# A change to a kernel

A Trainium2 kernel in raw Bass. Each change is traced through the code before it is run; then its result is given, and at the end why.

## The inputs

From the reference program:

~~~python
kernel_name = 'mk_decoder_postln_d4_seqx_r8_480f0d'
~~~

The reference program's inputs, by name, type and shape:

~~~text
x: float32 [8, 256, 256]
ctx_2048: float32 [8, 64, 256]
mask_BxS2_bk0: bool [8, 64]
L0_attn_W_qkv: float32 [768, 256]
L0_attn_b_qkv: float32 [768]
L0_attn_W_out: float32 [256, 256]
L0_attn_b_out: float32 [256]
L0_xattn_Wq: float32 [256, 256]
L0_xattn_bq: float32 [256]
L0_xattn_Wkv: float32 [256, 512]
L0_xattn_bkv: float32 [512]
L0_xattn_Wp: float32 [256, 256]
L0_xattn_bp: float32 [256]
L0_ffn_w1: float32 [704, 256]
L0_ffn_w2: float32 [704, 256]
L0_ffn_w3: float32 [256, 704]
L1_attn_w_qkv: float32 [5120, 256]
L1_attn_w_o: float32 [256, 2048]
L1_attn_q_norm_w: float32 [128]
L1_attn_q_norm_b: float32 [128]
L1_attn_k_norm_w: float32 [128]
L1_attn_k_norm_b: float32 [128]
L1_xattn_wq: float32 [256, 256]
L1_xattn_bq: float32 [256]
L1_xattn_wkv: float32 [512, 256]
L1_xattn_bkv: float32 [512]
L1_xattn_wp: float32 [256, 256]
L1_xattn_bp: float32 [256]
L1_ffn_w1: float32 [1024, 256]
L1_ffn_g1: float32 [256]
L1_ffn_w2: float32 [1024, 256]
L1_ffn_g2: float32 [256]
L1_ffn_w3: float32 [256, 1024]
L1_ffn_g3: float32 [1024]
L2_attn_Wq: float32 [256, 256]
L2_attn_Wk: float32 [256, 256]
L2_attn_Wv: float32 [256, 256]
L2_attn_Wo: float32 [256, 256]
L2_attn_rms_w: float32 [256]
L2_xattn_Wq: float32 [256, 256]
L2_xattn_Wg: float32 [256, 256]
L2_xattn_bg: float32 [256]
L2_xattn_Wkv: float32 [512, 256]
L2_xattn_Wo: float32 [256, 256]
L2_ffn_gate_w: float32 [1024, 256]
L2_ffn_gate_b: float32 [1024]
L2_ffn_val_w: float32 [1024, 256]
L2_ffn_val_b: float32 [1024]
L2_ffn_out_w: float32 [256, 1024]
L2_ffn_out_b: float32 [256]
L3_attn_Wq: float32 [256, 4096]
L3_attn_Wk: float32 [256, 512]
L3_attn_Wv: float32 [256, 512]
L3_attn_Wo: float32 [4096, 256]
L3_attn_q_norm_w: float32 [128]
L3_attn_k_norm_w: float32 [128]
L3_ffn_w_gate: float32 [1024, 256]
L3_ffn_w_up: float32 [1024, 256]
L3_ffn_w_down: float32 [256, 1024]
~~~

## The kernel

This version passes the check below. Parts that the changes do not touch are left out, as marked.

~~~python
from contextlib import ExitStack
import numpy as np
import concourse.bass as bass
from concourse import mybir
P = 128
SEQS = 8
TOK = 256
TT = TOK // P
DM = 256
KC = DM // P
CTX = 64
HEADS = 16
DH = DM // HEADS
PAD = 32
PCH = HEADS * PAD // P
WIDE = 128
# ... lines 17 to 29 left out
AX = mybir.AxisListType
BLOBS = [
# ... lines 32 to 54 left out
    return sum(columns(s) for _, s in entries)
class Views(dict):
    def __init__(self, tile, entries):
        at = 0
# ... lines 59 to 69 left out
        self.eng, self.own, self.count = eng, own, {}
    def __call__(self, ins, sem=None, free=False):
        sem = self.own if sem is None else sem
# ... lines 73 to 76 left out
class Core:
# ... lines 78 to 82 left out
        self.X = self.sb("X", [P, (SEQS + 2) * TT, DM])
# ... lines 84 to 96 left out
        self.On = self.sb("On", [P, TT, DM])
# ... lines 98 to 102 left out
        self.ps = ctx.enter_context(nc.psum_tensor("ps", [P, 8, 512], F32))
        self.loaded = [ctx.enter_context(nc.semaphore(f"loaded_{name}")) for name, _ in BLOBS]
    def sb(self, name, shape, dt=F32):
        return self.ctx.enter_context(self.nc.sbuf_tensor("s_" + name, shape, dt))
    def bank(self, n, dt=F32):
        b = self.ps[:, n, :]
        return b if dt is F32 else b.bitcast(dt)
class Sublayer:
    def __init__(self, core, n):
        self.core, self.nc = core, core.nc
# ... lines 113 to 125 left out
    def sb(self, name, shape, dt=F32):
        return self.ctx.enter_context(self.nc.sbuf_tensor(f"{self.tag}_{name}", shape, dt))
    def sem(self, *names):
        new = [self.ctx.enter_context(self.nc.semaphore(f"{self.tag}_{name}")) for name in names]
        self.sems += new
        return new
    def clear(self):
        with self.nc.Block() as block:
            @block.gpsimd
            def _(pool):
                numbers = sorted(s.num for s in self.sems)
                first = numbers[0]
                for n, after in zip(numbers, numbers[1:] + [None]):
                    if after != n + 1:
                        pool.sem_clear(range(first, n + 1))
                        first = after
# ... lines 142 to 144 left out
    def pe_turn_x(self, pe, bank=0, t=0):
# ... lines 146 to 152 left out
    def act_xT(self, a, bank=0, t=0):
# ... lines 154 to 167 left out
    def pe_project_on(self, pe, w, bank=1, t=0, tiles=range(TT)):
# ... lines 169 to 179 left out
    def vec_norm(self, v, i, bank, bias=None, apart=False):
# ... lines 181 to 203 left out
    def vec_norm_scale(self, v, at, t=0):
# ... lines 205 to 210 left out
    def vec_add_y(self, v, at, bank, bias, t=0):
# ... lines 212 to 219 left out
            def _(pe):
                self.pe_turn_on(pe)
                self.pe_project_on(pe, w)
            @block.scalar
            def _(a):
                self.act_oT(a)
            @block.vector
            def _(eng):
                v = Counted(eng, self.vec_step)
                self.vec_add_y(v, SEQS, 1, bias)
                self.vec_norm_of(v, SEQS)
            @block.gpsimd
            def _(g):
                self.pool_rstd(g)
# ... lines 234 to 237 left out
            def _(eng):
                self.vec_norm_of(Counted(eng, self.vec_step), SEQS)
            @block.gpsimd
            def _(g):
                self.pool_rstd(g)
# ... lines 243 to 247 left out
def over(ap, n):
    return ap.rearrange("p (o d) -> p o d", o=1).broadcast_to([ap.shape[0], n, ap.shape[1]])
def spread(ap, n):
    return ap.rearrange("p (h o) -> p h o", o=1).broadcast_to([ap.shape[0], ap.shape[1], n])
def project(pe, out, lhs, rhs, n=KC):
    for k in range(n):
        last = pe.matmul(out, lhs(k), rhs(k), start=(k == 0), stop=(k == n - 1))
    return last
def causal_scores(pe, c, bank, q, k, K=slice(0, P)):
# ... lines 257 to 260 left out
        last = pe.matmul(out[:, j * P:(j + 1) * P], c.idb[:], c.causal[:], start=False, stop=True)
# ... lines 262 to 269 left out
    U = SEQS * PAIRS
# ... lines 271 to 288 left out
        qT = S.sb("qT", [P, 2, 2, KC, TOK])
        kT = S.sb("kT", [P, 2, KC, TOK])
        V = S.sb("V", [P, 2, TT, HEADS * PAD])
        OT = S.sb("OT", [P, 2, 4, TOK])
        pr = S.sb("probs", [P, 4, 2, 3 * P])
# ... lines 294 to 301 left out
        halves = side.rearrange("p (j d) -> p j d", j=2)
# ... lines 303 to 366 left out
                    v(e.tensor_tensor(heads_of(V[:, i % 2, j, :])[:, :, 0:DH], heads_of(halves[:, j, :]), heads_of(w["bv"]), ALU.add),
                      side_vec if j == TT - 1 else None, free=True)
# ... lines 369 to 379 left out
            def _(sp):
                prefetch(sp)
# ... lines 382 to 497 left out
            def _(g):
                g.wait_ge(S.loaded, 16)
                for i in range(SEQS):
                    if i:
                        g.wait_ge(side_vec, vec_through(("Y", i - 1)))
                        S.pool_rstd(g, i - 1)
                    g.tensor_tensor(Xb[:], c.X[:, (i + 1) * TT:(i + 2) * TT, :], over(w["bo"], TT), ALU.add).then_inc(xb_ready, 1)
                S.pool_rstd(g, SEQS - 1)
# ... lines 506 to 510 left out
    v(e.tensor_reduce(am, heads_of(x), AX.X, ALU.max, apply_absolute_value=True))
# ... lines 512 to 515 left out
def sublayer_l0_cross(core, n, prefetch):
    nc, c = core.nc, core
    KEYS = SEQS * CTX
    KT = KEYS // P
    ROWS = 4 * DH
    QCH = HEADS * ROWS // P
    PAIRS = TT * HEADS // 2
    U = SEQS * PAIRS
# ... lines 524 to 545 left out
    with Sublayer(core, n) as S:
        w = S.w
        row = S.sb("row", [P, TT, DM])
        kx = c.oT
        tmp = S.sb("tmp", [P, TT, DM])
# ... lines 551 to 554 left out
        kT = S.sb("kT", [P, QCH, KEYS], BF16)
        qT = S.sb("qT", [P, 2, QCH, TOK], BF16)
# ... lines 557 to 562 left out
        sm = S.sb("sums", [P, 2, 2 * HEADS])
# ... lines 564 to 570 left out
        turned = S.sem("turned_0", "turned_1", "turned_2", "turned_3")
        ctxT = c.k["cT"].rearrange("p k b m -> p k (b m)")
        side = c.bank(7)
        halves = side.rearrange("p (j d) -> p j d", j=2)
# ... lines 575 to 635 left out
                v(e.tensor_tensor(row[:], halves, over(w["bq"], TT), ALU.add), side_vec)
# ... lines 637 to 663 left out
        with nc.Block() as block:
            @block.sync
            def _(sp):
                prefetch(sp)
                for p in range(U):
                    sp.wait_ge(exp_ready, p + 1)
                    if p >= 4:
                        sp.wait_ge(o_made, p - 3)
                    sp.dma_start_transpose(out=pT[:, p % 4].rearrange("p x (t q) -> p (x t) q", q=P), in_=flat(pf[:, p % 4])).then_inc(
                        turned[p % 4], 16)
# ... lines 674 to 731 left out
            def _(a):
                def exps(p):
# ... lines 734 to 737 left out
                    for x in range(2):
                        at = j * HEADS + 2 * m + x
# ... lines 740 to 762 left out
            def _(eng):
                v = Counted(eng, S.vec_step)
                def maxima(p):
# ... lines 766 to 768 left out
                    for x in range(2):
                        at = j * HEADS + 2 * m + x
# ... lines 771 to 787 left out
                    v(eng.tensor_tensor(x, c.bank(t)[:, 0:DM], w["bk"], ALU.add))
                    quantize_heads(v, x, am[:, 0:HEADS], ks[:, 0, :], inv[:, 0:HEADS], tmp[:, 0, :])
                    v(eng.tensor_tensor(heads_of(x), heads_of(tmp[:, 0, :]), spread(ks[:, 0, :], DH), ALU.mult), k_rows)
                for f in range(KC):
                    eng.wait_ge(vT_ready, f + 1)
                    a_, s_, i_ = (vsc[:, f, x:x + 1] for x in range(3))
# ... lines 794 to 887 left out
    NS = SEQS
# ... lines 889 to 899 left out
            def _(sp):
                prefetch(sp)
            @block.tensor
            def _(pe):
                mean_pe(pe)
            @block.scalar
            def _(a):
                mean_act(a)
                ternary_act(a)
            @block.vector
            def _(eng):
                v = Counted(eng, S.vec_step)
                mean_vec(v)
                v(eng.tensor_scalar(mean[:, 0:3], mean[:, 0:3], 1e-8, None, ALU.add))
                ternary_vec(v)
# ... lines 915 to 952 left out
            def _(a):
                S.act_xT(a)
                for s in range(NS):
                    for m in range(FCH):
                        g = FCH * s + m
                        a.wait_ge(gates_made, g + 1)
                        if g >= 2:
                            a.wait_ge(h_ready, g - 1)
                        a.activation(sg[0:rows[m], g % 2, :], c.bank(2 + g % 4)[0:rows[m], 0:TOK],
                                     ACT.Sigmoid).then_inc(sig_ready, 1)
                    if s + 1 < NS:
                        S.act_xT(a, t=s + 1)
# ... lines 965 to 999 left out
            def _(g):
                for t in range(NS):
                    S.pool_rstd(g, t)
        S.clear()
def sublayer_ternary_ffn(core, n, prefetch, kind):
# ... lines 1005 to 1014 left out
    with Sublayer(core, n) as S:
# ... lines 1016 to 1032 left out
        if norms:
            xs = S.sb("xs", [P, DM])
# ... lines 1035 to 1041 left out
        (sums_ready, sums_made, inv_ready, part_ready, w_ready, xi_ready, xi_turned, xiT_ready, gu_made, silu_ready, gu_used,
         hscale_ready, hround_ready, hiT_ready, y_tile, xscale_ready, xround_ready) = S.sem(
            "sums_ready", "sums_made", "inv_ready", "part_ready", "w_ready", "xi_ready", "xi_turned", "xiT_ready", "gu_made",
            "silu_ready", "gu_used", "hscale_ready", "hround_ready", "hiT_ready", "y_tile", "xscale_ready", "xround_ready")
        last_sums_ready, rows_done = S.sem("last_sums_ready", "rows_done")
        last_stage = kind == "L3F"
        if norms:
            ln_ready, xsum_ready, xmean_ready, xrr_ready, hsum_ready, hmean_ready, hrr_ready = S.sem(
                "ln_ready", "xsum_ready", "xmean_ready", "xrr_ready", "hsum_ready", "hmean_ready", "hrr_ready")
        if biases:
            pre_ready, = S.sem("pre_ready")
        if hadamard:
            u_ready, u_turned, uT_ready, had_made = S.sem("u_ready", "u_turned", "uT_ready", "had_made")
        hq_turned = S.sem("hq_turned_0", "hq_turned_1")
# ... lines 1056 to 1061 left out
        with nc.Block() as block:
# ... lines 1063 to 1142 left out
            def _(a):
                def square_input(t):
                    if t:
                        a.wait_ge(xsum_ready, t)
                    a.activation(xs[:], row(t), ACT.Square, accum_out=ss[:, t, 0:1]).then_inc(xsum_ready, 1)
                def silu(t, hf):
# ... lines 1149 to 1152 left out
                    else:
# ... lines 1154 to 1156 left out
                        a.activation(gt[:, g % 2, :], c.bank(1 + 2 * (g % 2)), ACT.Silu,
                                     scale=f[:, t, 0:1]).then_inc(silu_ready, 1)
# ... lines 1159 to 1166 left out
                def round_hidden(t):
# ... lines 1168 to 1174 left out
                    a.activation(hq[:, t % 2, :], x, ACT.Copy, scale=rq[:, t, 2:3]).then_inc(hround_ready, 1)
                def prepare(m):
                    a.wait_ge(inv_ready, 1)
                    if norms:
                        a.activation(parts[m], parts[m], ACT.Tanh, scale=inv[:, m:m + 1]).then_inc(part_ready, 1)
                    elif m == 1:
                        a.activation(parts[1], parts[1], ACT.Identity, bias=c.magic[:, 0:1], scale=inv[:, 1:2]).then_inc(part_ready, 1)
                    elif m == 2:
                        a.activation(parts[2], parts[2], ACT.Identity, bias=c.magic[:, 0:1], scale=inv[:, 2:3]).then_inc(part_ready, 1)
# ... lines 1184 to 1191 left out
                if norms:
                    a.wait_ge(inv_ready, 1)
                    a.activation(lnp[:, 0:3], mean[:, 0:3], ACT.Ln, bias=c.ones[:, 0:1]).then_inc(ln_ready, 1)
                    a.activation(lnm[:, 0:3], mean[:, 0:3], ACT.Ln, bias=c.ones[:, 0:1], scale=-1.0).then_inc(ln_ready, 1)
# ... lines 1196 to 1233 left out
            def _(eng):
# ... lines 1235 to 1352 left out
                def norm(t):
                    eng.wait_ge(S.rstd_ready, t + 1)
                    v(eng.tensor_scalar(row(t), c.R[:, t % 2, :], c.mv[:, t % 2, 0:1], c.rs[:, t % 2:t % 2 + 1],
                                        ALU.subtract, ALU.mult), rows_done)
                eng.wait_ge(S.loaded, 16)
                v(eng.tensor_reduce(tot[:, 0:1], parts[0], AX.X, ALU.add, apply_absolute_value=True), sums_ready, free=True)
# ... lines 1359 to 1370 left out
                if norms:
                    eng.wait_ge(ln_ready, 2)
                    v(eng.tensor_tensor(wsc[:, 0:3], lnp[:, 0:3], lnm[:, 0:3], ALU.subtract))
# ... lines 1374 to 1415 left out
        S.clear()
def sublayer_l1_cross(core, n, prefetch):
    nc, c = core.nc, core
    HC = HEADS // KC
    PAIRS = HEADS // 2
    VW = 2 * DH + 2
    U = TT * KC
    NS = SEQS
    with Sublayer(core, n) as S:
        w = S.w
        tmp = S.sb("tmp", [P, TT, DM])
        wqT = S.sb("wqT", [P, KC, DM])
        wpT = S.sb("wpT", [P, KC, DM])
# ... lines 1429 to 1438 stand in the diff
        xs, os_ = (S.sb(x, [P, 2, TT]) for x in ("xscale", "oscale"))
        xn, on = (S.sb(x, [P, TT, DM], I16) for x in ("xn", "on"))
        bqs = S.sb("bqs", [P, KC])
        Ob = S.sb("Ob", [P, TT, DM])
        Xb = c.Xc
        mx = S.sb("mx", [P, U, HC])
        ri = S.sb("ri", [P, PAIRS, 2])
        (w_ready, w_turned, w_taken, ctx_ready, kv_made, xq_ready, q_made, q_ready, kd_ready, vd_ready, scores_made, diff_ready,
         exp_ready, turned, turned_ready, o_made, o_read, x_scaled, x_rounded, o_scaled, o_rounded, xb_ready, bqs_ready) = S.sem(
# ... lines 1448 to 1453 stand in the diff
            v(e.tensor_scalar(sc[:], am[:], 1.0 / 127.0, 1e-8, ALU.mult, ALU.max))
            v(e.reciprocal(inv[:], sc[:]))
            for k in range(TT):
                v(e.tensor_scalar(tmp[:, k, :], x[:, k, :], inv[:, k:k + 1], MAGIC, ALU.mult, ALU.add), free=k == 0)
            for k in range(TT):
                v(e.tensor_scalar(out[:, k, :], tmp[:, k, :], MAGIC, sc[:, k:k + 1], ALU.subtract, ALU.mult), sem, free=k == 0)
        def row_scales(v, out, x, sem):
            e = v.eng
            v(e.tensor_reduce(am[:], x, AX.X, ALU.max, apply_absolute_value=True))
            v(e.tensor_scalar(out[:, 0, :], am[:], 1.0 / 127.0, 1e-8, ALU.mult, ALU.max))
            v(e.reciprocal(out[:, 1, :], out[:, 0, :]), sem, free=True)
        def act_quantize(a, out, x, whole, scales, rounded, first, ready):
            for k in range(TT):
                a.activation(whole[:, k, :], x[:, k, :], ACT.Copy, scale=scales[:, 1, k:k + 1]).then_inc(rounded, 1)
            for k in range(TT):
# ... lines 1469 to 1476 stand in the diff
            a.wait_ge(o_scaled, i + 1)
            if i:
                a.wait_ge(S.oT_made, i)
            act_quantize(a, c.On, Ob[:], on, os_, o_rounded, TT * i, S.on_ready)
        def pe_turn_xq(pe, t=0):
            pe.wait_ge(xq_ready, TT * (t + 1))
# ... lines 1483 to 1485 left out
            for k in range(KC):
                for j in range(TT):
                    last = pe.transpose(xt[:, k, j * P:(j + 1) * P], Xq[:, j, k * P:(k + 1) * P], c.k["ident"])
            last.then_inc(S.xT_made, 1)
        def pe_q(pe, t=0):
            pe.wait_ge(S.xT_ready, t + 1)
            for ch in range(KC):
                last = project(pe, c.bank(0)[:, ch * TOK:(ch + 1) * TOK], lambda k: wqT[:, k, ch * P:(ch + 1) * P],
                               lambda k: c.XT[:, k, :])
            last.then_inc(q_made, 1)
        def act_q(a, b, t=0):
            a.wait_ge(q_made, t + 1)
            for ch in range(KC):
                a.activation(qT[:, b, ch, :], c.bank(0)[:, ch * TOK:(ch + 1) * TOK], ACT.Identity, bias=bqs[:, ch:ch + 1],
# ... lines 1500 to 1506 stand in the diff
        with nc.Block() as block:
            @block.sync
            def _(sp):
                prefetch(sp)
            @block.vector
# ... lines 1512 to 1539 stand in the diff
                for ch in range(KC):
# ... lines 1541 to 1552 stand in the diff
                        pe.wait_ge(w_taken, t - 1)
# ... lines 1554 to 1600 stand in the diff
                    pe.wait_ge(turned_ready, u + 1)
                    if b and u % U == 0:
                        pe.wait_ge(vd_ready, b)
# ... lines 1604 to 1615 left out
                    if i:
                        pe.wait_ge(S.y_read, i)
                    S.pe_project_on(pe, wpT, 7, i)
# ... lines 1619 to 1626 stand in the diff
                        values(u - 2)
                    if r == 0 and b + 1 < NS:
                        pe_turn_xq(pe, b)
# ... lines 1630 to 1636 left out
            def _(a):
                def take(u):
                    a.wait_ge(turned, u + 1)
                    if u >= 2:
                        a.wait_ge(o_made, u - 1)
                    a.copy(pT[:, u % 2, :], c.bank(3)).then_inc(turned_ready, 1)
                act_xq(a, 1, 0)
                for u in range((NS + 2) * U):
# ... lines 1645 to 1651 stand in the diff
                        if b:
                            a.wait_ge(q_made, b)
                        S.act_xT(a, t=b)
# ... lines 1655 to 1658 left out
                    if r == 3 and b + 2 < NS:
                        act_xq(a, b + 2, b + 1)
# ... lines 1661 to 1663 left out
                        S.act_oT(a, 6, b - 1)
            @block.vector
            def _(eng):
                v = Counted(eng, S.vec_step)
                def differences(u):
# ... lines 1669 to 1677 stand in the diff
                    if b:
                        eng.wait_ge(o_rounded, TT * b)
                        eng.wait_ge(S.on_ready, TT * b)
                    for j in range(TT):
                        o = c.bank(1 + j)[:, 0:PAIRS * VW].rearrange("p (g c) -> p g c", g=PAIRS)
                        v(eng.reciprocal(ri[:], o[:, :, 2 * DH:]))
                        v(eng.tensor_tensor(Ob[:, j, :].rearrange("p (g u d) -> p g u d", u=2, d=DH),
                                            o[:, :, 0:2 * DH].rearrange("p g (u d) -> p g u d", u=2),
                                            ri[:].rearrange("p g (u o) -> p g u o", o=1).broadcast_to([P, PAIRS, 2, DH]),
                                            ALU.mult), o_read if j else None)
                    row_scales(v, os_, Ob[:], o_scaled)
                def residual(i):
                    eng.wait_ge(S.y_made, i + 1)
# ... lines 1691 to 1697 stand in the diff
                        differences(u)
                    if r == 0 and b >= 3:
# ... lines 1700 to 1704 left out
                    if r == 3 and b + 2 < NS:
                        eng.wait_ge(xq_ready, TT * (b + 1))
                        row_scales(v, xs, c.X[:, (b + 3) * TT:(b + 4) * TT, :], x_scaled)
            @block.gpsimd
            def _(g):
                for b in range(NS + 2):
                    if b + 1 < NS:
                        if b:
                            g.wait_ge(scores_made, U * b)
                            g.wait_ge(o_made, U * b)
                        pool_keys_values(g, (b + 1) % 2, b + 1)
                    if b >= 2:
                        if b > 2:
                            g.wait_ge(S.y_read, b - 2)
                        g.tensor_tensor(Xb[:], c.X[:, (b - 1) * TT:b * TT, :], over(w["bp"], TT), ALU.add).then_inc(xb_ready, 1)
                        S.pool_rstd(g, b - 2)
        S.clear()
def sublayer_grouped_attn(core, n, prefetch, kind):
# ... lines 1723 to 1725 left out
    KV, REP = 4, H // 4
    NG = H // 4
    HALF = WIDE // 2
    U = SEQS * H
# ... lines 1730 to 1742 left out
    before = {(i, g): tasks[k - 1][1:] if k else None for k, (_, i, g) in enumerate(tasks)}
# ... lines 1744 to 1763 left out
    with Sublayer(core, n) as S:
        w = S.w
        G1 = S.sb("G1", [P, 2, TT, WIDE])
        G2 = S.sb("G2", [P, 2, TT, WIDE])
        GB = S.sb("GB", [P, 2, TT, WIDE]) if gated else None
# ... lines 1769 to 1782 left out
        qT = S.sb("qT", [P, 2, 4, TOK])
        kT = S.sb("kT", [P, 2, KV, TOK])
        V = S.sb("V", [P, 2, TT, KV * WIDE])
        if gated:
            at = width(BLOBS[n + 1][1])
            GT = c.region[(n + 1) % 2][:, at:at + H * TOK].rearrange("p (h t) -> p h t", h=H)
        OT = S.sb("OT", [P, 4, TOK])
        pr = S.sb("probs", [P, 4, 3 * P])
        prT = S.sb("probsT", [P, 2, 3 * P])
        nmx, sm, ri = (S.sb(x, [P, H, TT]) for x in ("negmax", "sums", "rsums"))
        (v_made, v_ready, rows_made, sq_ready, stat_ready, pow_ready, nmr_ready, normed,
         rot_ready, side_made, side_taken, scores_made, max_ready, exp_ready, probs_ready, probs_turned, probsT_ready,
         o_made, o_used, part_made, part_added) = S.sem(
# ... lines 1796 to 1805 left out
        def pe_rows(pe, i, g, j):
# ... lines 1807 to 1815 left out
            project(pe, c.bank(j), lambda k: XT(i)[:, k, j * P:(j + 1) * P], lambda k: wt[:, k, :]).then_inc(
# ... lines 1817 to 1839 left out
        def act_side(a, x):
# ... lines 1841 to 1847 left out
            else:
                if i:
                    a.wait_ge(o_used, (i - 1) * H + g + 2)
                a.activation(GT[:, g:g + 2, :].rearrange("p h t -> p (h t)"), c.bank(2), ACT.Tanh, scale=0.5).then_inc(side_taken, 1)
# ... lines 1852 to 1861 left out
        def act_norm(a, i, g, j):
# ... lines 1863 to 1866 left out
            for s in range(4):
                last = a.activation(qn[:, j, s * P:(s + 1) * P], c.bank(j)[:, s * P:(s + 1) * P], ACT.Identity,
                                    scale=rstd[:, j, 4 * slot(g) + s:4 * slot(g) + s + 1], bias=nmr[:, j, s:s + 1])
# ... lines 1870 to 1925 left out
        with nc.Block() as block:
            @block.sync
            def _(sp):
                prefetch(sp)
            @block.tensor
            def _(pe):
                def scores(u):
                    i, h = u // H, u % H
                    g, s = h // 4 + 1, h % 4
                    if s % 2 == 0:
                        pe.wait_ge(side_taken, side_order["half", i, g, s // 2] + 1)
                    if u >= 2:
                        pe.wait_ge(max_ready, u - 1)
                    bank = c.bank(4 + u % 2)
                    pe.matmul(bank[:, 0:P], qT[:, g % 2, s, 0:P], kT[:, i % 2, h // REP, 0:P], start=True, stop=True)
                    pe.matmul(bank[:, P:3 * P], qT[:, g % 2, s, P:TOK], kT[:, i % 2, h // REP, :], start=True,
                              stop=True).then_inc(scores_made, 1)
                def turn(u):
# ... lines 1944 to 1946 left out
                    turn_probs(pe, c.bank(6), pr[:, u % 4, :], c.k["ident"]).then_inc(probs_turned, 1)
# ... lines 1948 to 1984 left out
            def _(a):
                def exps(u):
# ... lines 1987 to 1990 left out
                    for j in range(TT):
                        cols = slice(0, P) if j == 0 else slice(P, 3 * P)
                        last = a.activation(pr[:, u % 4, cols], ms[:, u % 2, cols], ACT.Exp, bias=nmx[:, h, j:j + 1],
                                            scale=-1.0, accum_out=sm[:, h, j:j + 1])
                    last.then_inc(exp_ready, 1)
# ... lines 1996 to 2025 left out
            def _(eng):
                v = Counted(eng, S.vec_step)
                def maxima(u):
# ... lines 2029 to 2032 left out
                    eng.wait_ge(scores_made, u + 1)
                    if u >= 2:
                        eng.wait_ge(exp_ready, u - 1)
                    s = c.bank(4 + u % 2)
                    for j in range(TT):
                        cols = slice(0, P) if j == 0 else slice(P, 3 * P)
                        last = eng.tensor_tensor_reduce(
                            out=ms[:, u % 2, cols], in0=s[:, cols], in1=hidden[:, P - j * P:2 * P],
                            scale=-1.0 if gated else nrs[:, j, 4 + h:5 + h], scalar=3e38, op0=ALU.add, op1=ALU.min,
# ... lines 2042 to 2045 left out
                def normalize(u):
                    eng.wait_ge(exp_ready, u + 1)
# ... lines 2048 to 2113 left out
            def _(p):
                for s in STEPS:
                    for i, g, j in stats_after.get(s - (not gated), []):
                        pool_pow(p, i, g, j)
                    if s >= H and (s - 6) % H == 0 and s - 6 <= U:
                        S.pool_rstd(p, (s - 6) // H - 1)
        S.clear()
def sublayer_l2_attn(core, n, prefetch):
    nc, c = core.nc, core
    HALF = DH // 2
    U = HEADS // 2
    NS = SEQS
    with Sublayer(core, n) as S:
# ... lines 2127 to 2131 left out
        qT = S.sb("qT", [P, 2, 2, PCH, TOK])
# ... lines 2133 to 2155 left out
        def vec_rotate(v, m, j, t=0):
# ... lines 2157 to 2160 left out
            sw, s_, x_ = heads_of(t2[:]), heads_of(sin), heads_of(x)
# ... lines 2162 to 2178 left out
            g.tensor_tensor(heads_of(kr[:]), heads_of(rp[:, 1, 0, :]), spread(w["kd"], PAD), ALU.mult).then_inc(decayed, 1)
        def pe_piece(pe, x, t=0):
# ... lines 2181 to 2187 left out
            for ch in range(2 if x < 4 else PCH):
                for j in range(TT if x < 4 else 1):
                    src = rp[:, x // 2, j, (x % 2 * 2 + ch) * P:(x % 2 * 2 + ch + 1) * P] if x < 4 else qr[:, ch * P:(ch + 1) * P]
                    at = ch * TOK + j * P if x < 4 else ch * P
# ... lines 2192 to 2228 left out
        def vec_sum(v, at, t=0):
# ... lines 2230 to 2236 left out
            def _(sp):
                prefetch(sp)
            @block.vector
            def _(eng):
                v = Counted(eng, S.vec_step)
                v(eng.memset(rp[:], 0.0))
                eng.wait_ge(S.loaded, 16)
                for m, j in ((0, 0), (1, 0), (0, 1), (1, 1)):
                    vec_rotate(v, m, j)
                for k in range(PCH):
                    v(eng.tensor_scalar(w["wo"][:, k, :], w["wo"][:, k, :], w["rms"][:, k:k + 1], None, ALU.mult))
                v(eng.memset(OT[:], 0.0))
                v(eng.memset(sq[:], 0.0))
                vec_kv(v)
            @block.gpsimd
            def _(g):
                g.memset(V[:], 0.0).then_inc(v_ready, 1)
                pool_decay(g)
            @block.tensor
            def _(pe):
                pe.wait_ge(S.loaded, 16)
                pe_turn_rows(pe, 0)
                for j in range(TT):
                    pe_qk(pe, j)
                pe_v(pe)
                for x in range(5):
                    pe_piece(pe, x)
                pe.wait_ge(v_ready, TT + 1)
                pe_kv(pe, 0)
            @block.scalar
            def _(a):
                S.act_xT(a)
                a.wait_ge(v_ready, 1)
                act_v(a, 0)
                for x in range(5):
                    act_piece(a, 0, x)
        S.clear()
        with nc.Block() as block:
            @block.tensor
            def _(pe):
# ... lines 2277 to 2279 left out
                def scores(p):
# ... lines 2281 to 2285 left out
                    for x in range(2):
                        for j in range(TT):
                            t = slice(j * P, (j + 1) * P)
                            for u in (2 * p, 2 * p + 1):
                                at, chunks = heads(u)
# ... lines 2291 to 2294 left out
                def values(p):
# ... lines 2296 to 2307 left out
                    for x, ch in enumerate(chunks):
                        for j in range(TT):
                            for u in (2 * p, 2 * p + 1):
                                at, _ = heads(u)
# ... lines 2312 to 2370 left out
            def _(eng):
                v = Counted(eng, S.vec_step)
                def decay(u):
# ... lines 2374 to 2377 left out
                    for x in range(2):
                        s_ = c.bank(4 + u % 2)[:, x * TOK:(x + 1) * TOK].rearrange("p (j t) -> p j t", j=TT)
# ... lines 2380 to 2398 left out
            def _(g):
                for b in range(NS):
                    pool_squares(g, b, 2 * b)
                    pool_rs(g, b)
                    pool_decay(g, b)
                    S.pool_rstd(g, b)
# ... lines 2405 to 2407 left out
            def _(pe):
                for j in range(TT):
                    pe_y(pe, j)
                pe_squares(pe)
            @block.vector
            def _(eng):
                v = Counted(eng, S.vec_step)
                vec_variance(v)
                vec_sum(v, SEQS)
                S.vec_norm_of(v, SEQS)
            @block.gpsimd
            def _(g):
                pool_squares(g, 0, 0)
                pool_rs(g)
                S.pool_rstd(g)
        S.clear()
def sublayer_l2_cross(core, n, prefetch):
    nc, c = core.nc, core
    HC = HEADS // KC
    CW = P + HC
    NS = SEQS
    with Sublayer(core, n) as S:
# ... lines 2430 to 2433 left out
        KV = S.sb("KV", [P, 2, KC, CW])
# ... lines 2435 to 2444 left out
            def _(sp):
                prefetch(sp)
# ... lines 2447 to 2463 left out
            def _(a):
                for m in range(SEQS // 2):
                    a.wait_ge(k_min, m + 1)
                    a.activation(ke[:, m], km[:, m], ACT.Exp).then_inc(k_exp, 1)
# ... lines 2468 to 2527 left out
            def _(a):
                for s in range(NS + 3):
                    if s >= 3:
                        S.act_oT(a, 5, s - 3)
                    t = s - 1
                    if 0 <= t < NS:
                        a.wait_ge(q_min, t + 1)
                        a.activation(qe[:], qm[:], ACT.Exp).then_inc(q_exp, 1)
                        a.wait_ge(g_sum, t + 1)
                        a.activation(gt[:, t % 2], gt[:, t % 2], ACT.Tanh, scale=0.5).then_inc(g_ready, 1)
                    if s < NS:
                        S.act_xT(a, t=s)
# ... lines 2540 to 2582 left out
            def _(g):
                for s in range(NS + 3):
                    if s < NS:
                        if s:
                            g.wait_ge(S.xT_made, s)
                        g.tensor_copy(c.Xc[:], c.X[:, bass.ds((s + 1) * TT, TT), :]).then_inc(S.x_copied, 1)
                        if s >= 2:
                            g.wait_ge(o_made, s - 1)
                        g.tensor_copy(KV[:, s % 2].rearrange("p f d -> p (f d)"),
                                      KVall[:, s].rearrange("p f d -> p (f d)")).then_inc(kv_copied, 1)
                    if s >= 3:
                        S.pool_rstd(g, s - 3)
# ... lines 2595 to 2597 left out
    NS = SEQS
# ... lines 2599 to 2606 left out
        pr = S.sb("pr", [P, TT, CTX])
        pT = S.sb("pT", [CTX, TT, P])
        nmx, sm, ri = (S.sb(x, [P, 2, TT]) for x in ("negmax", "sums", "rsums"))
        ci_ready, scores_made, max_ready, exp_ready, turned, turned_ready = S.sem(
            "ci_ready", "scores_made", "max_ready", "exp_ready", "turned", "turned_ready")
        with nc.Block() as block:
            @block.sync
            def _(sp):
                prefetch(sp)
                sp.wait_ge(S.loaded, 16)
            @block.vector
            def _(eng):
                v = Counted(eng, S.vec_step)
                v(eng.tensor_copy(mk[:], c.mask[:].bitcast(U8)))
                v(eng.tensor_scalar(mn[:], mk[:], -NEG, NEG, ALU.mult, ALU.add))
                v(eng.tensor_reduce(valid[:], heads_of(mk[:], SEQS), AX.X, ALU.max))
                v(eng.tensor_scalar(mk[:], mk[:], float(DM) ** -0.5, None, ALU.mult))
# ... lines 2624 to 2727 left out
        core = Core(nc, ctx)
        x_loaded = ctx.enter_context(nc.semaphore("x_loaded"))
        made = ctx.enter_context(nc.semaphore("made"))
        core.x_rest = ctx.enter_context(nc.semaphore("x_rest"))
        core.stored = ctx.enter_context(nc.semaphore("stored"))
        core.out = out.rearrange("b (t p) d -> p (b t) d", p=P)
# ... lines 2734 to 2739 left out
            def _(sp):
                rows = x.rearrange("b (t p) d -> p (b t) d", p=P)
                sp.dma_start(core.const[:], const).then_inc(x_loaded, 16)
                sp.dma_start(core.X[:, TT:2 * TT, :], rows[:, 0:TT, :]).then_inc(x_loaded, 16)
                load(sp, START)
                sp.dma_start(core.X[:, 2 * TT:(SEQS + 1) * TT, :], rows[:, TT:, :]).then_inc(core.x_rest, 16)
                sp.dma_start(core.mask[:], mask).then_inc(core.x_rest, 16)
                sp.wait_ge(x_loaded, 32)
                if START:
                    sp.wait_ge(core.x_rest, 32)
            @block.gpsimd
            def _(g):
                g.memset(core.ones[:], 1.0)
                g.memset(core.mhalf[:], -0.5)
                g.memset(core.magic[:], MAGIC)
                g.memset(core.X[:, 0:TT, :], 0.0)
                g.memset(core.X[:, (SEQS + 1) * TT:, :], 0.0)
            @block.vector
            def _(v):
                v.wait_ge(x_loaded, 32)
                v.tensor_copy(core.idb[:], core.k["ident"])
                v.tensor_copy(core.idh[:], core.k["ident"])
                v.tensor_copy(core.causal[:], core.k["causal"])
# ... lines 2763 to 2767 left out
            def _(sp):
                if STOP < len(SUBLAYERS):
                    for i in range(SEQS):
                        store(core, sp, i)
                sp.wait_ge(core.stored, 16 * SEQS)
# ... lines 2773 to 2782 left out
def _layout(a):
# ... lines 2784 to 2796 left out
    halves = np.concatenate([np.arange(0, WIDE, 2), np.arange(1, WIDE, 2)])
# ... lines 2798 to 2805 left out
    W = a["L1_attn_w_qkv"].T
# ... lines 2807 to 2877 left out
~~~

## The check

Each version is built for the chip and then run in the instruction-level simulator with its race detector on. The run must end, and the outputs must be finite and agree with the reference within bounds. A version can fail by a data race, a semaphore race, a deadlock, NaN or inf, wrong values, a read of memory that it has not written, or a refusal by the build. The simulator fills memory that was never written with NaN and refuses most reads of bytes that still belong to an earlier tile. The race detector takes semaphore waits and drains, with what follows from them, as order. Queue order serves between TensorE's matmuls and transposes, except in the row-tile case below; on another engine it does not order a compute instruction's write after an earlier compute instruction's read, whatever the distance. It also counts as data races, when nothing orders them, two engines on one PSUM bank and 32-partition quadrant, reads included; two matmuls from different row tiles of one tiling mode into one bank and quadrant; and two Pool instructions in which different Q7 cores both read or both write the same 16 partitions, the cores being counted from each operand's start partition. A wait on an engine's compute instruction covers its earlier compute instructions. Most reads of SBUF or PSUM bytes last written under another tensor's name are refused, padding included.

## Change 1, to the kernel above

~~~diff
--- before.py
+++ after.py
@@ -1429,10 +1429,11 @@
         ctx2 = S.sb("ctx2", [P, KC, SEQS, 2, CTX])
         kT = S.sb("kT", [P, KC, SEQS + 1, CTX])
         Vall = S.sb("Vall", [P, SEQS + 1, PAIRS, VW])
-        kd = S.sb("kd", [P, 2, KC, HC, CTX])
+        kd = S.sb("kd", [P, 2, KC, 2, CTX])
+        halves = S.sb("halves", [P, 2])
         Vd = S.sb("Vd", [P, 2, PAIRS, VW])
         qT = S.sb("qT", [P, 2, KC, TOK])
-        pr = S.sb("pr", [P, 2, HC * CTX])
+        pr = S.sb("pr", [P, 4, HC * CTX])
         pT = S.sb("pT", [P, 2, HC * CTX])
         Xq = S.sb("Xq", [P, TT, DM])
         am, sc, inv = (S.sb(x, [P, TT]) for x in ("am", "sc", "inv"))
@@ -1448,6 +1449,9 @@
             "w_ready", "w_turned", "w_taken", "ctx_ready", "kv_made", "xq_ready", "q_made", "q_ready", "kd_ready", "vd_ready",
             "scores_made", "diff_ready", "exp_ready", "turned", "turned_ready", "o_made", "o_read", "x_scaled", "x_rounded", "o_scaled",
             "o_rounded", "xb_ready", "bqs_ready")
+        x0_scaled, x1_scaled, kt_ready, ones_ready, v_biased, v_masked = S.sem("x0_scaled", "x1_scaled", "kt_ready", "ones_ready",
+                                                                              "v_biased", "v_masked")
+        biased = (tmp, Ob)
         def quantize_rows(v, out, x, sem):
             e = v.eng
             v(e.tensor_reduce(am[:], x, AX.X, ALU.max, apply_absolute_value=True))
@@ -1469,8 +1473,8 @@
                 a.wait_ge(rounded, first + k + 1)
                 a.activation(out[:, k, :], whole[:, k, :], ACT.Copy, scale=scales[:, 0, k:k + 1]).then_inc(ready, 1)
         def act_xq(a, seq, i):
-            a.wait_ge(x_scaled, i + 1)
             if i:
+                a.wait_ge(x_scaled, i)
                 a.wait_ge(S.xT_made, i)
             act_quantize(a, Xq, c.X[:, (seq + 1) * TT:(seq + 2) * TT, :], xn, xs, x_rounded, TT * i, xq_ready)
         def act_on(a, i):
@@ -1500,7 +1504,7 @@
                              scale=DH ** -0.5).then_inc(q_ready, 1)
         def pool_keys_values(g, b, at):
             for ch in range(KC):
-                last = g.tensor_tensor(kd[:, b, ch], over(kT[:, ch, at, :], HC), spread(w["hm"], CTX), ALU.mult)
+                last = g.tensor_tensor(kd[:, b, ch], over(kT[:, ch, at, :], 2), spread(halves[:], CTX), ALU.mult)
             last.then_inc(kd_ready, 1)
             g.tensor_copy(Vd[:, b].rearrange("p g c -> p (g c)"), Vall[:, at].rearrange("p g c -> p (g c)")).then_inc(vd_ready, 1)
         rows = [w["wq"][:, t:t + 1, :] for t in range(KC)] + [w["wp"][:, t:t + 1, :] for t in range(KC)]
@@ -1512,28 +1516,28 @@
             def _(eng):
                 v = Counted(eng, S.vec_step)
                 eng.wait_ge(S.loaded, 16)
+                row_scales(v, xs, c.X[:, TT:2 * TT, :], x0_scaled)
                 quantize_rows(v, w["wq"], w["wq"], w_ready)
                 quantize_rows(v, w["wp"], w["wp"], w_ready)
+                v(eng.tensor_scalar(bqs[:], w["bq"], DH ** -0.5, None, ALU.mult), bqs_ready, free=True)
+                v(eng.tensor_reduce(halves[:], w["hm"].rearrange("p (h u) -> p u h", u=2), AX.X, ALU.add))
                 v(eng.memset(kT[:, :, SEQS, :], 0.0), free=True)
+                eng.wait_ge(kv_made, 1)
+                for ch in range(KC):
+                    v(eng.tensor_scalar(kT[:, ch, 0:SEQS, :], c.bank(ch).rearrange("p (s m) -> p s m", s=SEQS),
+                                        w["bk"][:, ch:ch + 1], None, ALU.add), kt_ready, free=True)
                 v(eng.memset(Vall[:, SEQS], 0.0), free=True)
                 for u in range(2):
                     v(eng.tensor_scalar(Vall[:, 0:SEQS, :, 2 * DH + u], c.ones[:, 0:SEQS * PAIRS].rearrange("p (s g) -> p s g", s=SEQS),
-                                        w["um"][:, u:u + 1], None, ALU.mult), free=True)
-                eng.wait_ge(kv_made, 1)
-                for ch in range(KC):
-                    v(eng.tensor_scalar(kT[:, ch, 0:SEQS, :], c.bank(ch).rearrange("p (s m) -> p s m", s=SEQS),
-                                        w["bk"][:, ch:ch + 1], None, ALU.add))
-                for s_ in range(SEQS):
-                    eng.wait_ge(kv_made, 2 + s_ // 2)
-                    t_ = tmp[:, s_ % 2, :]
-                    v(eng.tensor_tensor(t_, c.bank(2 + s_ // 2)[:, (s_ % 2) * DM:(s_ % 2 + 1) * DM], w["bv"], ALU.add))
-                    for u in range(2):
-                        v(eng.tensor_scalar(Vall[:, s_, :, u * DH:(u + 1) * DH],
-                                            t_.rearrange("p (g u d) -> p g u d", u=2, d=DH)[:, :, u, :], w["um"][:, u:u + 1], None,
-                                            ALU.mult))
-                v(eng.memset(c.On[:], 0.0))
-                v(eng.tensor_scalar(bqs[:], w["bq"], DH ** -0.5, None, ALU.mult), bqs_ready, free=True)
-                row_scales(v, xs, c.X[:, TT:2 * TT, :], x_scaled)
+                                        w["um"][:, u:u + 1], None, ALU.mult), ones_ready, free=True)
+                eng.wait_ge(xq_ready, TT)
+                row_scales(v, xs, c.X[:, 2 * TT:3 * TT, :], x1_scaled)
+                for p in range(SEQS // 2):
+                    eng.wait_ge(kv_made, 2 + p)
+                    if p >= 2:
+                        eng.wait_ge(v_masked, 2 * (p - 1))
+                    v(eng.tensor_tensor(biased[p % 2][:], c.bank(2 + p).rearrange("p (s d) -> p s d", s=2), over(w["bv"], 2),
+                                        ALU.add), v_biased)
             @block.tensor
             def _(pe):
                 pe.wait_ge(S.loaded, 16)
@@ -1541,12 +1545,6 @@
                     last = project(pe, c.bank(ch), lambda k: w["wk"][:, k, ch * P:(ch + 1) * P],
                                    lambda k: c.k["cT"][:, k].rearrange("p s m -> p (s m)"))
                 last.then_inc(kv_made, 1)
-                pe.wait_ge(ctx_ready, 2)
-                for s_ in range(SEQS):
-                    last = project(pe, c.bank(2 + s_ // 2)[:, (s_ % 2) * DM:(s_ % 2 + 1) * DM],
-                                   lambda k: ctx2[:, k, s_].rearrange("p r m -> p (r m)"), lambda k: w["wv"][:, k, :])
-                    if s_ % 2:
-                        last.then_inc(kv_made, 1)
                 pe.wait_ge(w_ready, 4)
                 for t, row in enumerate(rows):
                     if t >= 2:
@@ -1554,47 +1552,73 @@
                     for k in range(KC):
                         last = pe.transpose(c.bank(6 + t % 2)[:, k * P:(k + 1) * P], row[:, 0, k * P:(k + 1) * P], c.k["ident"])
                     last.then_inc(w_turned, 1)
+                pe.wait_ge(kt_ready, KC)
                 pe_turn_xq(pe)
+                pe.wait_ge(ctx_ready, 2)
+                def context_values(p):
+                    for s_ in range(2 * p, 2 * p + 2):
+                        last = project(pe, c.bank(2 + p)[:, (s_ % 2) * DM:(s_ % 2 + 1) * DM],
+                                       lambda k: ctx2[:, k, s_].rearrange("p r m -> p (r m)"), lambda k: w["wv"][:, k, :])
+                    last.then_inc(kv_made, 1)
+                context_values(0)
                 pe.wait_ge(w_taken, KC)
                 pe_q(pe)
+                for p in range(1, SEQS // 2):
+                    context_values(p)
             @block.scalar
             def _(a):
+                a.wait_ge(x0_scaled, 1)
+                act_xq(a, 0, 0)
                 for t in range(len(rows)):
                     a.wait_ge(w_turned, t + 1)
                     out = (wqT if t < KC else wpT)[:, :, (t % KC) * P:(t % KC + 1) * P]
                     a.copy(out, c.bank(6 + t % 2)[:, 0:KC * P].rearrange("p (k t) -> p k t", k=KC)).then_inc(w_taken, 1)
-                act_xq(a, 0, 0)
                 S.act_xT(a)
+                def mask_values(p):
+                    a.wait_ge(v_biased, p + 1)
+                    for u in range(2):
+                        a.activation(Vall[:, 2 * p:2 * p + 2].rearrange("p s g c -> p (s g) c")[:, :, u * DH:(u + 1) * DH],
+                                     biased[p % 2][:].rearrange("p t (g u d) -> p (t g) u d", u=2, d=DH)[:, :, u, :], ACT.Copy,
+                                     scale=w["um"][:, u:u + 1]).then_inc(v_masked, 1)
+                mask_values(0)
                 a.wait_ge(bqs_ready, 1)
                 act_q(a, 0)
+                for p in range(1, SEQS // 2):
+                    mask_values(p)
             @block.gpsimd
             def _(g):
                 for u in range(2):
                     g.tensor_copy(ctx2[:, :, :, u, :], c.k["cT"]).then_inc(ctx_ready, 1)
-        S.clear()
-        with nc.Block() as block:
-            @block.gpsimd
-            def _(g):
+                g.memset(c.On[:], 0.0)
+                g.wait_ge(kt_ready, KC)
+                g.wait_ge(ones_ready, 2)
+                g.wait_ge(v_masked, 2)
                 pool_keys_values(g, 0, 0)
         S.clear()
         with nc.Block() as block:
             @block.tensor
             def _(pe):
-                def scores(u):
-                    b, j, ch = u // U, u // KC % TT, u % KC
-                    if b and u % U == 0:
+                def scores(p):
+                    b, j = p // TT, p % TT
+                    if b and j == 0:
                         pe.wait_ge(q_ready, KC * b)
                         pe.wait_ge(kd_ready, b)
-                    if u >= 2:
-                        pe.wait_ge(diff_ready, u - 1)
-                    pe.matmul(c.bank(4 + u % 2), qT[:, b % 2, ch, j * P:(j + 1) * P], kd[:, b % 2, ch].rearrange("p h m -> p (h m)"),
-                              start=True, stop=True).then_inc(scores_made, 1)
+                    if p:
+                        pe.wait_ge(diff_ready, KC * p)
+                    for s_ in range(4):
+                        for ch in range(KC):
+                            g = (s_ + 2 * ch) % 4
+                            r = slice(2 * DH * g, 2 * DH * (g + 1))
+                            last = pe.matmul(c.bank(4 + ch)[:, g * P:(g + 1) * P], qT[r, b % 2, ch, j * P:(j + 1) * P],
+                                             kd[r, b % 2, ch].rearrange("p u m -> p (u m)"), start=True, stop=True)
+                            if s_ == 3:
+                                last.then_inc(scores_made, 1)
                 def turn(u):
                     pe.wait_ge(exp_ready, u + 1)
                     if u:
                         pe.wait_ge(turned_ready, u)
                     for g in range(4):
-                        last = pe.transpose(c.bank(3)[:, g * P:(g + 1) * P], pr[:, u % 2, g * P:(g + 1) * P], c.k["ident"])
+                        last = pe.transpose(c.bank(3)[:, g * P:(g + 1) * P], pr[:, u % 4, g * P:(g + 1) * P], c.k["ident"])
                     last.then_inc(turned, 1)
                 def values(u):
                     b, j, ch = u // U, u // KC % TT, u % KC
@@ -1619,8 +1643,8 @@
                 scores(0)
                 for u in range((NS + 2) * U):
                     b, r = u // U, u % U
-                    if u + 1 < NS * U:
-                        scores(u + 1)
+                    if u % 2 and u + 1 < NS * U:
+                        scores((u + 1) // KC)
                     if 1 <= u <= NS * U:
                         turn(u - 1)
                     if 2 <= u < NS * U + 2:
@@ -1645,7 +1669,7 @@
                     b, r = u // U, u % U
                     if u < NS * U:
                         a.wait_ge(diff_ready, u + 1)
-                        a.activation(pr[:, u % 2, :], pr[:, u % 2, :], ACT.Exp).then_inc(exp_ready, 1)
+                        a.activation(pr[:, u % 4, :], pr[:, u % 4, :], ACT.Exp).then_inc(exp_ready, 1)
                     if 1 <= u <= NS * U:
                         take(u - 1)
                     if r == 0 and b + 1 < NS:
@@ -1669,9 +1693,9 @@
                     eng.wait_ge(scores_made, u + 1)
                     s_ = c.bank(4 + u % 2).rearrange("p (h m) -> p h m", h=HC)
                     v(eng.tensor_reduce(mx[:, u % U, :], s_, AX.X, ALU.max))
-                    if u >= 2:
-                        eng.wait_ge(turned, u - 1)
-                    v(eng.tensor_tensor(pr[:, u % 2, :].rearrange("p (h m) -> p h m", h=HC), s_, spread(mx[:, u % U, :], CTX),
+                    if u >= 4:
+                        eng.wait_ge(turned, u - 3)
+                    v(eng.tensor_tensor(pr[:, u % 4, :].rearrange("p (h m) -> p h m", h=HC), s_, spread(mx[:, u % U, :], CTX),
                                         ALU.subtract), diff_ready, free=True)
                 def outputs(b):
                     eng.wait_ge(o_made, U * (b + 1))
@@ -1691,7 +1715,6 @@
                     eng.wait_ge(xb_ready, i + 1)
                     v(eng.tensor_tensor(c.R[:], Xb[:], c.bank(7).rearrange("p (j d) -> p j d", j=TT), ALU.add), S.y_read)
                     S.vec_norm_stats(v)
-                row_scales(v, xs, c.X[:, 2 * TT:3 * TT, :], x_scaled)
                 for u in range((NS + 2) * U + 1):
                     b, r = u // U, u % U
                     if u < NS * U:
~~~

### Trace

1. Hunks in order.
- Buffers: `kd` shrinks its fourth dimension from HC=8 to 2; `halves` [P, 2] is new; `pr` grows from 2 to 4 slots.
- Semaphores: six new ones. `biased = (tmp, Ob)` reuses two tiles.
- `act_xq`: the wait on `x_scaled` now applies only for i>0 and takes the value i.
- `pool_keys_values`: multiplies two copies of kT by `halves`.
- Setup block, vector: row scales of x0 come first, then weights, `bqs`, `halves`, kT, ones columns, row scales of x1, and four biased pairs.
- Setup block, PE: the V projections move into `context_values(p)`, banks 2 to 5.
- Setup block, scalar: gains `mask_values`. Pool: gains the `c.On` memset and the first `pool_keys_values`; the separate block is gone.
- Steady block: `scores(p)` writes banks 4 and 5 with 32-row matmuls, `pr` is indexed by u % 4, and the leading `row_scales` is removed.

2. Are the values of `kd` right? HC = 16/2 = 8, and a head has 16 partitions. Partition p of a chunk belongs to head p//16. If `hm` is the one-hot head mask that the old code multiplied by, `w["hm"].rearrange("p (h u) -> p u h", u=2)` reduced over h gives 1 at the parity of that head. Rows 32g..32g+31 hold heads 2g and 2g+1. The product lands in columns g*128 + u*64 + m, which is head 2g+u, the same column as in the old layout (h m). The arithmetic matches; each contraction has only its 32 useful rows.

3. Who writes `halves` before Pool reads it? The vector reduce precedes the kT writes, which increment `kt_ready`. Pool does `g.wait_ge(kt_ready, KC)`, and a wait on an engine's compute instruction covers its earlier compute ones. The memset of `kT[:, :, SEQS, :]` is covered too. The copy into `Vd` reads `Vall[:, 0]`: the ones columns are behind `ones_ready` 2, the masked values behind `v_masked` 2. All of its bytes have a writer.

4. Biased tiles. Trip p=0 writes tmp from bank 2 after `kv_made` 2; p=1 writes Ob after 3; p=2 rewrites tmp after `v_masked` 2, which is both reads of p=0; p=3 rewrites Ob after 4. Scalar reads tmp after `v_biased` 1, and so on. The merge "p t (g u d) -> p (t g) u d" has t step 256 and g step 32 with 8 g's, so it is regular. The output step in Vall is VW=34 per pair and 8*34 per sequence, also regular. Scalar's writes and vector's ones columns are disjoint.

5. Setup PSUM. Banks 0 and 1 hold the key product. The vector reads them and increments `kt_ready`; the next PE write into bank 0 comes behind `pe.wait_ge(kt_ready, KC)`. Banks 2 to 5 are each filled once and read after `kv_made` 2+p. Banks 6 and 7 are used for weight turns with `w_taken`. The exact bank of `pe_turn_xq` is left out, but the first step of the V products does not begin until after it in PE order.

6. Can setup deadlock? Vector waits `xq_ready` TT; scalar needs `x0_scaled` 1 and `x_rounded`, both made by earlier work. Scalar then waits `w_turned`, from PE after `w_ready` 4, which vector issues before its `xq_ready` wait. `mask_values(0)` needs pair 0, whose `context_values(0)` comes before `pe_q`. `q_made` needs only `xT_ready` and `w_taken`, done earlier. No cycle appears.

7. x scales across blocks. The x1 scales overwrite `xs` only after `xq_ready` TT, so scalar is done with the x0 scales. In the steady block `act_xq(a, 1, 0)` has no wait on `x_scaled`, and the block boundary orders it. At b=0, r=3 vector makes `x_scaled` 1; `act_xq(a, 2, 1)` waits for 1. The last is b=5: value 6 and i=6. Counts agree.

8. Steady counts. U=4, TT=2, KC=2. `scores(0)` runs first; at u=1 `scores(1)` waits `diff_ready` 2, made by differences 0 and 1 from `scores_made` 1 and 2. At u=3 `scores(2)` waits 4 and needs q and kd of b=1, as before. The last call is at u=29: scores(15), waiting 30, which differences(29) supplies. `pr` slot 0 is reused at u=4 after `turned` 1, the turn of u=0. No deadlock shows.

9. Now the matmuls inside `scores(p)`. The loop gives g = (s_ + 2*ch) % 4:
- s_=0: rows 0:32 to bank 4 columns 0:128; rows 64:96 to bank 5 columns 256:384.
- s_=1: rows 32:64 to bank 4 columns 128:256; rows 96:128 to bank 5 columns 384:512.
- s_=2: rows 64:96 to bank 4; rows 0:32 to bank 5.
- s_=3: rows 96:128 to bank 4; rows 32:64 to bank 5.

Each has 128 stationary columns, so it writes all four quadrants. Does anything order the first write of bank 4 (row tile 0) against the third instruction (row tile 32)? The only waits, on `q_ready` and `kd_ready` and `if p: pe.wait_ge(diff_ready, KC * p)`, are ahead of the whole group, and they are absent for p=0. The lone instruction between them goes to bank 5 from row tile 64 and supplies no wait.

10. Do disjoint columns save it? The Trainium skill's PSUM page says that two TensorE writes from different row tiles of one tiling mode into one bank and quadrant raise a collision. Its rule is by bank and quadrant, not address, and the check says queue order does not serve across row tiles. All eight matmuls have the same 32-row, 128-column shape, hence one mode. The alternation by `ch` keeps neighbours in separate banks, but four row tiles still write each bank. This pair is unordered in scores(0) and again in every later call.

11. A side effect: `scores_made` is incremented only by the s_=3 matmuls, from row tiles 96 and 32. The check lets a wait on a compute instruction cover an engine's earlier compute instructions, so the vector read itself adds nothing worse. The finding stays with the PE writes.

12. Weighing. Setup reorderings, `halves`, the masking pipeline and the semaphore counts close. The unordered writes of bank 4 by row tiles 0 and 32 in scores(0) exist on every schedule, with values otherwise right. The forecast is a data race reported as a PSUM bank conflict between row tiles.

Verdict before the run: it fails with a data race (chance of passing: 8 in 100).

### Result

The version failed with a data race.

~~~text
PsumBankConflict: PSUM bank conflict (core 0): PE WRITE(ps) and the earlier PE WRITE(ps) both use PSUM bank 4, partitions 0-31, and nothing orders them: the earlier instruction is PE instruction #5306 and engine PE is only synchronized with PE instructions through #5305. PSUM collision: two Tensor Engine matmuls from different row tiles (stationary operands at SBUF partitions 0 and 32, tiling mode 32x128) write the same PSUM bank quadrant (partitions 0-127 and 0-127) without ordering. The PE array runs different row tiles of one tiling mode concurrently; on trn2 this is NRT error 1004 (PSUM_COLLISION) at 4 or more fp32 columns per matmul and silently wrong sums at 1-2 columns.
Prior Instruction I-17977 :  PE Matmult out=[dt.float32@ps_set+2048:[[4096, 128], [1, 128]]] in=[dt.float32@L1X_kd_set:[[512, 32], [1, 128]], dt.float32@L1X_qT_set:[[1024, 32], [1, 128]]] start_tensor_calc=True stop_tensor_calc=True tile_size=(32, 128) tile_position=(0, 0) 
Current Instruction I-17979 :  PE Matmult out=[dt.float32@ps_set+2176:[[4096, 128], [1, 128]]] in=[dt.float32@L1X_kd_set+16384:[[512, 32], [1, 128]], dt.float32@L1X_qT_set+32768:[[1024, 32], [1, 128]]] start_tensor_calc=True stop_tensor_calc=True tile_size=(32, 128) tile_position=(32, 0) 
~~~

## Trying a fix

Steps 9 and 10 found it: #5306, row tile 0, and I-17979, row tile 32, write bank 4 unordered, since #5305 is the last PE instruction waited for. Two score banks hold four row tiles, so each step of `s_` needs a completion wait.

~~~diff
--- before.py
+++ after.py
@@ -1452,4 +1452,5 @@
         x0_scaled, x1_scaled, kt_ready, ones_ready, v_biased, v_masked = S.sem("x0_scaled", "x1_scaled", "kt_ready", "ones_ready",
                                                                               "v_biased", "v_masked")
+        tiles_made, = S.sem("tiles_made")
         biased = (tmp, Ob)
         def quantize_rows(v, out, x, sem):
@@ -1607,4 +1608,6 @@
                         pe.wait_ge(diff_ready, KC * p)
                     for s_ in range(4):
+                        if s_:
+                            pe.wait_ge(tiles_made, KC * (3 * p + s_))
                         for ch in range(KC):
                             g = (s_ + 2 * ch) % 4
@@ -1612,6 +1615,5 @@
                             last = pe.matmul(c.bank(4 + ch)[:, g * P:(g + 1) * P], qT[r, b % 2, ch, j * P:(j + 1) * P],
                                              kd[r, b % 2, ch].rearrange("p u m -> p (u m)"), start=True, stop=True)
-                            if s_ == 3:
-                                last.then_inc(scores_made, 1)
+                            last.then_inc(scores_made if s_ == 3 else tiles_made, 1)
                 def turn(u):
                     pe.wait_ge(exp_ready, u + 1)
~~~

Each pair now waits for both matmuls of the pair before it; the two within a pair use banks 4 and 5. Each group adds six to `tiles_made`, matching `KC * (3 * p + s_)`, and `diff_ready` orders successive groups. One semaphore is added. The main risk is hidden: `scores(p)` waits one difference further than before, which could deadlock against left-out vector lines, and the two `scores_made` increments come from different row tiles. Chance of passing: 80 in 100.

The patched version passed the check.

The run confirms that the waits on `tiles_made` order the row tiles in each score bank and that the feared deadlock is absent; the patched version was not run on a chip. The patch cures the fault and keeps the 32-row scores. It gives up overlap between pairs, and each wait also covers the other bank's matmul, more than the bank rule asks. The forecast's deadlock risk was about left-out lines.

## Why change 1 failed

Two TensorE writes from different row tiles of one tiling mode into one bank and quadrant need an order other than the queue's, whatever columns they use. The rule stands in the check and on the Trainium skill's PSUM page. Before the change each score matmul took all 128 rows, so only one row tile wrote. A chip would be harmed too: that page measured error 1004 at 4 or more fp32 columns, and here there are 128.

The trace in hindsight. Steps 9 and 10 decided it and hold. Recounted: the eight (bank, row) assignments, `scores(15)` waiting for 30, the last `x_scaled` value 6, and the g step of 32 all hold. Step 2 rested on the layout of `hm`, and step 5 on the bank of `pe_turn_xq`, both left out. The patched version leaves the setup block and the layout of `kd` as changed. Its pass supports steps 2 to 8 in the simulator: the outputs of the 32-row scores agree with the reference, and neither a race nor a deadlock was hidden behind the first report.

To carry over. When a full-height matmul is split into row slices that run as separate row tiles, list for each PSUM bank and quadrant which row tiles write it; disjoint columns, or alternating banks between neighbours, do not order two of them.
